# A change to a kernel

A Trainium2 kernel in Tile. Each change is traced through the code before it is run; then its result is given, and at the end why.

## The inputs

The reference program's inputs, by name, type and shape:

~~~text
x: float32 [8, 512, 256]
cond_1024: float32 [8, 256]
mask_BxS_bk1: bool [8, 512]
L0_cond_Wq: float32 [256, 256]
L0_cond_bq: float32 [256]
L0_cond_Wk: float32 [256, 256]
L0_cond_bk: float32 [256]
L0_cond_Wv: float32 [256, 256]
L0_cond_bv: float32 [256]
L0_cond_Wo: float32 [256, 256]
L0_cond_bo: float32 [256]
L0_cond_Wln1: float32 [256, 512]
L0_cond_bln1: float32 [512]
L0_cond_Wln2: float32 [256, 512]
L0_cond_bln2: float32 [512]
L0_cond_W1: float32 [256, 1024]
L0_cond_b1: float32 [1024]
L0_cond_W2: float32 [1024, 256]
L0_cond_b2: float32 [256]
L1_cond_W_mod: float32 [256, 1536]
L1_cond_b_mod: float32 [1536]
L1_cond_W_qkv: float32 [256, 3072]
L1_cond_W_out: float32 [1024, 256]
L1_cond_b_out: float32 [256]
L1_cond_W1: float32 [256, 1024]
L1_cond_b1: float32 [1024]
L1_cond_W2: float32 [1024, 256]
L1_cond_b2: float32 [256]
L2_cond_qkv_w: float32 [768, 256]
L2_cond_qkv_b: float32 [768]
L2_cond_proj_w: float32 [256, 256]
L2_cond_proj_b: float32 [256]
L2_cond_fc1_w: float32 [1024, 256]
L2_cond_fc1_b: float32 [1024]
L2_cond_fc2_w: float32 [256, 1024]
L2_cond_fc2_b: float32 [256]
L2_cond_ada_w: float32 [1536, 256]
L2_cond_ada_b: float32 [1536]
L3_cond_norm1_w: float32 [256]
L3_cond_norm1_b: float32 [256]
L3_cond_norm2_w: float32 [256]
L3_cond_norm2_b: float32 [256]
L3_cond_adaln1_W: float32 [256, 768]
L3_cond_adaln1_b: float32 [768]
L3_cond_adaln2_W: float32 [256, 768]
L3_cond_adaln2_b: float32 [768]
L3_cond_in_proj_W: float32 [256, 1024]
L3_cond_conv_w: float32 [512, 1, 4]
L3_cond_conv_b: float32 [512]
L3_cond_x_proj_W: float32 [512, 80]
L3_cond_dt_proj_W: float32 [16, 512]
L3_cond_dt_proj_b: float32 [512]
L3_cond_A_log: float32 [512, 32]
L3_cond_Dp: float32 [512]
L3_cond_out_proj_W: float32 [512, 256]
L3_cond_w1: float32 [256, 384]
L3_cond_w2: float32 [256, 384]
L3_cond_w3: float32 [384, 256]
~~~

## The kernel

This version passes the check below. Parts that the changes do not touch are left out, as marked.

~~~python
from contextlib import ExitStack
import concourse.bass as bass
import concourse.tile as tile
from concourse import mybir
from concourse._compat import with_exitstack
F32 = mybir.dt.float32
U8 = mybir.dt.uint8
AF = mybir.ActivationFunctionType
ALU = mybir.AluOpType
AX = mybir.AxisListType
PSUM = bass.MemoryType.PSUM
B, L, D = 8, 512, 256
N_STATE, D_IN, DT_RANK = 32, 512, 16
N_Q, N_G = D_IN // 32, N_STATE // 4
NEG = 1.0e9
# ... lines 16 to 21 stand in the diff
    ("bmod0", 8), ("bq0", 4), ("bk0", 4), ("bo0", 2), ("b10", 8), ("b20", 2),
    ("bmod1", 12), ("bo1", 2), ("b11", 8), ("b21", 2),
    ("bmod2", 12), ("bq2", 4), ("bk2", 4), ("bo2", 2), ("b12", 8), ("b22", 2),
    ("bmod3", 12), ("n1w", 2), ("n1b", 2), ("n2w", 2), ("n2b", 2),
    ("convw", 16), ("convb", 4), ("dtb", 4), ("Dp", 4),
]
VEC = {}
for _n, _k in _VECS:
    VEC[_n] = (sum(k for _, k in VEC.values()), _k)
N_VEC = sum(k for _, k in _VECS)
class Cfg:
    def __init__(self, layer, hd, pad, n_groups, eps, gelu, mods):
        self.layer, self.hd, self.pad, self.n_groups = layer, hd, pad, n_groups
        self.hpc = 128 // pad
        self.nh = 4 * self.hpc
        self.qscale = float(hd) ** -0.5
        self.eps, self.gelu = eps, gelu
        self.sh1, self.sc1, self.g1, self.sh2, self.sc2, self.g2 = mods
CFGS = [
    Cfg(0, 16, 32, 1, 1e-5, AF.Gelu, (2, 0, None, 6, 4, None)),
    Cfg(1, 64, 64, 2, 1e-5, AF.Gelu, (0, 2, 4, 6, 8, 10)),
    Cfg(2, 16, 32, 1, 1e-6, AF.Gelu_apprx_tanh, (0, 2, 4, 6, 8, 10)),
]
def run_interleaved(*gens):
# ... lines 46 to 59 stand in the diff
    cpool = ctx.enter_context(tc.tile_pool(name="cpool", bufs=1))
    base = cpool.tile([128, C_BASE], F32, tag="base", name="base")
    nc.sync.dma_start(base, t["cst"][:, 0:C_BASE])
    ident = base[:, C_ID : C_ID + 128]
    mean_w = base[:, C_MEAN : C_MEAN + 128]
    vec = cpool.tile([128, N_VEC], F32, tag="vec", name="vec")
    nc.sync.dma_start(vec, t["vec"])
    eps_t = {}
    for e in (1e-5, 1e-6):
        eps_t[e] = cpool.tile([128, 1], F32, tag=f"eps{e}", name="eps_t")
        nc.vector.memset(eps_t[e], e)
    def vcol(name, i):
        o, k = VEC[name]
        assert i < k
        return vec[:, o + i : o + i + 1]
    dram = ctx.enter_context(tc.tile_pool(name="dram", bufs=1, space=bass.MemoryType.DRAM))
    x_mid = {
        (l, b): dram.tile([D, L], F32, tag=f"xm{l}_{b}", name="x_mid") for l in range(3) for b in range(B)
    }
    modT = []
    for l, n in enumerate((8, 12, 12, 12)):
        modT.append(cpool.tile([128, n, B], F32, tag=f"mod{l}", name="modT"))
    cT = cpool.tile([128, 2, B], F32, tag="cT", name="cT")
    sT = cpool.tile([128, 2, B], F32, tag="sT", name="sT")
    sc3 = [cpool.tile([128, 2, B], F32, tag=f"sc3{i}", name="sc3") for i in range(2)]
    sh3 = [cpool.tile([128, 2, B], F32, tag=f"sh3{i}", name="sh3") for i in range(2)]
    def use_exp_ln(pin=True):
        with tc.high_priority():
# ... lines 88 to 118 stand in the diff
        apool = actx.enter_context(tc.tile_pool(name="apool", bufs=1))
        a2 = actx.enter_context(tc.tile_pool(name="a2", bufs=2))
        ps = actx.enter_context(tc.tile_pool(name="ps", bufs=1, space=PSUM))
        def bank():
            return ps.tile([128, L], F32, tag="s", name="s", bufs=7)
        nc.sync.dma_start(cT, t["cT"].rearrange("(k p) n -> p k n", p=128))
        nc.scalar.activation(sT, cT, AF.Silu)
        use_exp_ln()
        held = {"norm": False, "g": False}
        PASS, DONE = 0, 2
        def passes(n):
            for _ in range(n):
                yield PASS
        def modulation(l):
            n = modT[l].shape[1]
            src = cT if l == 0 else sT
            held["g"] = True
            w = apool.tile([128, 2, n * 128], F32, tag="g", name="wmod")
            for i in range(2):
                cs = slice(i * n * 64, (i + 1) * n * 64)
                (nc.sync if l else nc.scalar).dma_start(
                    w[:, :, cs], t[f"wmod{l}"][:, cs].rearrange("(k p) m -> p k m", p=128)
                )
            yield from passes(6)
            mp = bank()
            for m in range(n):
                for k in range(2):
                    nc.tensor.matmul(
                        mp[:, m * B : (m + 1) * B], w[:, k, m * 128 : (m + 1) * 128], src[:, k, :],
                        start=k == 0, stop=k == 1,
                    )
            held["g"] = False
            o = VEC[f"bmod{l}"][0]
            nc.vector.tensor_tensor(
                modT[l],
                mp[:, 0 : n * B].rearrange("p (m b) -> p m b", b=B),
                vec[:, o : o + n, None].to_broadcast([128, n, B]),
                ALU.add,
            )
            for c0 in (0, 4) if l == 0 else (2, 8):
                nc.vector.tensor_scalar(
                    modT[l][:, c0 : c0 + 2, :], modT[l][:, c0 : c0 + 2, :], 1.0, None, ALU.add
                )
            yield DONE
        def late_modulations():
            for l in range(1, 4):
                yield from modulation(l)
            for i, (w, bias, s0, h0) in enumerate((("n1w", "n1b", 2, 0), ("n2w", "n2b", 8, 6))):
                ow, ob = VEC[w][0], VEC[bias][0]
                bw = vec[:, ow : ow + 2, None].to_broadcast([128, 2, B])
                bb = vec[:, ob : ob + 2, None].to_broadcast([128, 2, B])
                s = modT[3][:, s0 : s0 + 2, :]
                nc.vector.tensor_tensor(sc3[i], s, bw, ALU.mult)
                nc.vector.tensor_tensor(sh3[i], s, bb, ALU.mult)
                nc.vector.tensor_tensor(sh3[i], sh3[i], modT[3][:, h0 : h0 + 2, :], ALU.add)
        x_of = {}
        def load_x(l, b):
            if (l, b) in x_of:
                return
            x = apool.tile([128, 2, L], F32, tag="x", name="x", bufs=5)
            src = x_mid[l - 1, b] if l else t["xT"][:, b * L : (b + 1) * L]
            nc.sync.dma_start(x, src.rearrange("(k p) n -> p k n", p=128))
# ... lines 181 to 184 left out
        def load_attn(cfg, g=0):
            l = cfg.layer
            src = t[f"wqkv{l}"].rearrange("(k p) m -> p k m", p=128)
            w = apool.tile([128, 2, 1536 if l == 1 else 768], F32, tag="wqkv", name="wqkv")
            if l == 1:
                for i in range(3):
                    o = i * 1024 + g * 512
                    nc.sync.dma_start(w[:, :, i * 512 : (i + 1) * 512], src[:, :, o : o + 512])
            else:
                for i in range(2):
                    pad = a2.tile([128, 2, L], F32, tag="p", name="pad", bufs=N_P)
                    nc.sync.dma_start(pad, src[:, :, i * 512 : (i + 1) * 512])
                    for k in range(2):
                        dst = w[:, k, i * 256 : (i + 1) * 256].rearrange("p (h r) -> p h r", r=16)
# ... lines 199 to 216 left out
                w = apool.tile(shape, F32, tag=tag, name="w_" + tag)
# ... lines 218 to 221 left out
        for _ in modulation(0):
# ... lines 223 to 227 left out
        for i, name in enumerate(("bq0", "bk0", "bq2", "bk2")):
            o = VEC[name][0]
            src = vec[:, o : o + 4].rearrange("p (k e) -> p e k", e=2)
            for e in range(2):
                nc.tensor.matmul(
                    bank0[64 * e : 64 * e + 64, 2 * i : 2 * i + 2], pick, src[:, e, :], start=True, stop=True,
                    tile_position=(0, 64 * e),
# ... lines 235 to 269 left out
        def rows(cfg, j):
            return slice(j * cfg.pad, (j + 1) * cfg.pad)
        class Dense:
# ... lines 273 to 276 left out
            def step(self, streams, i=0):
                while len(streams) > i:
                    r = next(streams[i], None)
                    if r is not None:
                        return r
                    streams.pop(i)
                return PASS
            def product(self, share=3):
                self.turn += 1
                late = self.turn % share
                n = PASS if late else self.step(self.preps)
                n = n or self.step(self.posts) or self.step(self.posts, 1)
                return n or (self.step(self.preps) if late else PASS)
# ... lines 290 to 299 left out
        dense = Dense()
        def normed(x, sc, sh, eps, tag):
            if tag == "b":
                yield from passes(2)
            xs = apool.tile([128, L], F32, tag="half" + tag, name="xs")
            nc.gpsimd.tensor_tensor(xs, x[:, 0, :], x[:, 1, :], ALU.add)
            yield from passes(2)
            mu = bank()
            nc.tensor.matmul(mu, mean_w, xs, start=True, stop=True)
            h = apool.tile([128, 2, L], F32, tag="h" + tag, name="h")
            sq = apool.tile([128, 2, L], F32, tag="sq", name="sq")
# ... lines 311 to 316 left out
            var = bank()
# ... lines 318 to 333 left out
        def prep(u):
            cfg, b, l = u.cfg, u.b, u.cfg.layer
            before = units[u.idx - 2] if u.idx > 1 else None
# ... lines 337 to 426 left out
        def attend_q(us):
# ... lines 428 to 440 left out
            def weights(u, it, ss):
# ... lines 442 to 444 left out
                sums = a2.tile([128, 2], F32, tag="sums", name="sums", bufs=4)
# ... lines 446 to 501 left out
        def attend_k(us):
            cfg = us[0].cfg
            steps = [(u, n) for u in us for n in range(16)]
# ... lines 505 to 575 left out
        def residual(cfg, b, m, p, bias, gate):
            x = x_of[cfg.layer, b][:, m, :]
            if gate is not None:
                gate = modT[cfg.layer][:, gate + m, b : b + 1]
# ... lines 580 to 588 left out
        def long_product(w, m, srcs, first=0):
# ... lines 590 to 596 left out
        def post(us):
            u = us[-1]
            cfg, b, l = u.cfg, u.b, u.cfg.layer
            while not u.weighed:
                yield PASS
            if u.b == 0 and l:
                load_out(cfg)
                yield from passes(4)
            wo, w1, w2 = W["wo"], W["w1"], W["w2"]
            if l != 1:
                yield from passes(2)
                p = bank()
                for qt in range(4):
                    nc.tensor.transpose(
                        p[:, qt * 16 : (qt + 1) * 16], u.s16[:, qt * 128 : (qt + 1) * 128], ident[0:16, 0:16]
# ... lines 612 to 615 left out
                nc.gpsimd.tensor_copy(wide, rec[:, :, None].to_broadcast([128, 64, 16]))
# ... lines 617 to 619 left out
                for k in range(2):
                    p = bank()
                    for qt in range(4):
                        nc.tensor.transpose(
                            p[:, qt * 128 : (qt + 1) * 128], wide[:, qt, k * 128 : (k + 1) * 128], ident
                        )
                    nc.vector.tensor_tensor(u.ot[k], u.ot[k], p, ALU.mult)
                    yield 1
                yield PASS
            srcs = [v.ot[c] for v in us for c in sorted(v.ot)]
# ... lines 630 to 633 left out
            mod = modT[l]
            while held["norm"]:
                yield PASS
            held["norm"] = True
            for h in normed(x_of[l, b], col(mod, cfg.sc2, b), col(mod, cfg.sh2, b), cfg.eps, "a"):
                if isinstance(h, int):
                    yield h
            while held["g"]:
                yield PASS
            held["g"] = True
            g = apool.tile([128, 8, L], F32, tag="g", name="g")
            for c in range(8):
                p = plain(w1, c * 128, h, 2)
                if c % 2:
                    nc.scalar.activation(g[:, c, :], p, AF.Identity, bias=vcol(f"b1{l}", c))
                else:
                    nc.vector.tensor_scalar(g[:, c, :], p, vcol(f"b1{l}", c), None, ALU.add)
                yield DONE
            yield PASS
            held["norm"] = False
            nc.scalar.activation(g, g, cfg.gelu)
            use_exp_ln(pin=False)
            dense.want += GELU
            yield from passes(2)
# ... lines 658 to 662 left out
            held["g"] = False
            nc.sync.dma_start(x_mid[l, b].rearrange("(k p) n -> p k n", p=128), x_of.pop((l, b)))
        with tc.manual_schedule(
            engines={
                nc.tensor.engine, nc.vector.engine, nc.scalar.engine, nc.gpsimd.engine, nc.sync.engine
            }
        ):
            dense.preps += [prep(u) for u in units]
            dense.prepared(units[0])
            dense.posts.append(late_modulations())
            for l, cfg in enumerate(CFGS):
                us = [u for u in units if u.cfg is cfg]
                dense.posts += [post(us[i : i + cfg.n_groups]) for i in range(0, len(us), cfg.n_groups)]
                (attend_q if l == 1 else attend_k)(us)
            while dense.posts:
# ... lines 678 to 699 stand in the diff
            nc.scalar.activation(
# ... lines 701 to 845 stand in the diff
        todo = []
        def run_due(turns):
            for i in range(len(todo)):
                todo[i][0] -= turns
            while todo and todo[0][0] <= 0:
                todo.pop(0)[1]()
# ... lines 852 to 972 stand in the diff
    a = {k: np.asarray(v) for k, v in i.items()}
    def pad_heads(w, axis, hd=16, pad=32):
        w = np.moveaxis(w, axis, 0)
        z = np.zeros((w.shape[0] // hd, pad) + w.shape[1:], w.dtype)
        z[:, :hd] = w.reshape((-1, hd) + w.shape[1:])
        return np.moveaxis(z.reshape((-1,) + w.shape[1:]), 0, axis)
    r = {}
    r["xT"] = a["x"].reshape(B * L, D).T
    r["cT"] = a["cond_1024"].T
    r["mask"] = a["mask_BxS_bk1"].reshape(1, B * L)
# ... lines 983 to 994 left out
    r["bv0"] = a["L0_cond_bv"].reshape(1, D)
    r["bv2"] = a["L2_cond_qkv_b"][512:768].reshape(1, D)
# ... lines 997 to 1002 left out
    r["w_in"] = a["L3_cond_in_proj_W"]
    wx = a["L3_cond_x_proj_W"]
    r["w_x"] = np.concatenate([wx[:, DT_RANK:], wx[:, :DT_RANK]], 1)
    r["w_dt"] = a["L3_cond_dt_proj_W"]
    r["A_log"] = a["L3_cond_A_log"]
    r["w_out"] = a["L3_cond_out_proj_W"]
    r["w_g1"], r["w_g2"], r["w_g3"] = a["L3_cond_w1"], a["L3_cond_w2"], a["L3_cond_w3"]
    def head_bias(v, row=None):
        z = pad_heads(v, 0).copy()
        if row is not None:
            z.reshape(16, 32)[:, row] = 1.0
        return z
    conv = a["L3_cond_conv_w"].reshape(4, 128, 4).transpose(1, 0, 2).reshape(128, 16)
    vecs = {
# ... lines 1017 to 1027 left out
        "convb": a["L3_cond_conv_b"], "dtb": a["L3_cond_dt_proj_b"], "Dp": a["L3_cond_Dp"],
    }
    vec = np.zeros((128, N_VEC), f)
    for name, (o, k) in VEC.items():
        vec[:, o : o + k] = conv if name == "convw" else vecs[name].reshape(k, 128).T
    r["vec"] = vec
    c = np.zeros((128, C_END), f)
    c[:, C_ID : C_ID + 128] = np.eye(128)
    c[:, C_MEAN : C_MEAN + 128] = 1.0 / D
# ... lines 1037 to 1044 left out
def kernel(**inputs):
    import numpy as _np
    import concourse.bacc as _bacc
    from concourse.bass_utils import run_bass_kernel_spmd as _run
    nc = _bacc.Bacc("TRN2", target_bir_lowering=False, num_devices=1)
    laid, arrays, args = _layout(inputs), {}, {}
# ... lines 1051 to 1061 left out
~~~

## The check

Each version is built for the chip and then run in the instruction-level simulator with its race detector on. The run must end, and the outputs must be finite and agree with the reference within bounds. A version can fail by a data race, a semaphore race, a deadlock, NaN or inf, wrong values, a read of memory that it has not written, or a refusal by the build. The simulator fills memory that was never written with NaN and refuses most reads of bytes that still belong to an earlier tile. Tile gives a tile its slot at its first write; tiles of one tag take their slots in the order in which the code first writes them, while other ready work may be reordered; a deadlock over slots is found when the kernel is built.

## Change 1, to the kernel above

~~~diff
--- before.py
+++ after.py
@@ -16,6 +16,8 @@
 LEAD, K_RATE, Q_RATE = 6, 3.7, 6.0
 GELU = 4.0
 N_P, N_OT = 4, 11
+N_U, N_UT, N_DT, N_HS = 7, 5, 5, 4
+SUMS_LATE, DIAG, STAGGER, RATE, CREDIT = 3, "AAAA", 2, 4.0, 4.0
 C_ID, C_MEAN, C_EM, C_E32, C_E64 = 0, 128, 256, 384, 896
 C_BASE, C_END = 256, 1408
 _VECS = [
@@ -46,14 +48,6 @@
     live = list(gens)
     while live:
         live = [g for g in live if next(g, "end") != "end"]
-def paced(gen, n, first=0):
-    yield from (None for _ in range(first))
-    turns = 0.0
-    for _ in gen:
-        turns += n
-        while turns >= 1.0:
-            turns -= 1.0
-            yield None
 @with_exitstack
 def dit_mamba_kernel(ctx: ExitStack, tc: tile.TileContext, t, out):
     nc = tc.nc
@@ -88,31 +82,6 @@
             load = nc.scalar.preload_act_table_set("natural_log_exp_and_others")
             if pin:
                 tc.keep_in_program_order(load)
-    def layernorm(x, sc, sh, eps, hpool, tmp, ps, sq_tag="sq", fine=False):
-        mu = ps()
-        for k in range(2):
-            nc.tensor.matmul(mu, mean_w, x[:, k, :], start=k == 0, stop=k == 1)
-        if fine:
-            yield None
-        h = hpool.tile([128, 2, L], F32, tag="h", name="h")
-        nc.vector.tensor_tensor(h, x, mu[:, None, :].to_broadcast([128, 2, L]), ALU.subtract)
-        yield None
-        sq = tmp.tile([128, 2, L], F32, tag=sq_tag, name="sq")
-        nc.scalar.activation(sq, h, AF.Square)
-        if fine:
-            yield None
-        var = ps()
-        for k in range(2):
-            nc.tensor.matmul(var, mean_w, sq[:, k, :], start=k == 0, stop=k == 1)
-        yield None
-        r = tmp.tile([128, L], F32, tag="rstd", name="rstd")
-        nc.scalar.activation(r, var, AF.Ln, bias=eps_t[eps])
-        nc.scalar.activation(r, r, AF.Exp, scale=-0.5)
-        yield None
-        nc.gpsimd.tensor_tensor(h, h, r[:, None, :].to_broadcast([128, 2, L]), ALU.mult)
-        for k in range(2):
-            nc.gpsimd.tensor_scalar(h[:, k, :], h[:, k, :], sc(k), sh(k), ALU.mult, ALU.add)
-        yield h
     def col(tile_, c0, b):
         return lambda k: tile_[:, c0 + k, b : b + 1]
     with ExitStack() as actx:
@@ -678,22 +647,39 @@
                 dense.product()
     with ExitStack() as mctx:
         mp_ = mctx.enter_context(tc.tile_pool(name="mp", bufs=1))
-        m2 = mctx.enter_context(tc.tile_pool(name="m2", bufs=2))
-        mh = mctx.enter_context(tc.tile_pool(name="mh", bufs=1))
         scr = mctx.enter_context(tc.tile_pool(name="scr", bufs=2, space=bass.MemoryType.DRAM))
         ps_m = mctx.enter_context(tc.tile_pool(name="ps_m", bufs=1, space=PSUM))
         def bank():
             return ps_m.tile([128, L], F32, tag="bank", name="bank")
-        def load(name, shape, tag):
-            w = mp_.tile(shape, F32, tag=tag, name="w_" + tag)
-            nc.sync.dma_start(w, t[name].rearrange("(k p) m -> p k m", p=128))
-            return w
-        w_in = load("w_in", [128, 2, 1024], "w_in")
-        w_x = load("w_x", [128, 4, 80], "w_x")
+        conv_s = [scr.tile([128, 8, 128], F32, tag=f"cv{i}", name="conv_s", bufs=1) for i in range(2)]
+        order = ["w_x0", "cv0", "cv1"]
+        for b in range(B):
+            order += ["cv0", "cv1", "w_z0"] + ["w_x0", "cv0", "cv1"] * (b + 1 < B)
+        ring = {}
+        def fetch(name, tag="wp", bufs=2):
+            w = mp_.tile([128, 1024], F32, tag=tag, name="w", bufs=bufs)
+            if name in ("w_x0", "w_z0"):
+                src, k = t["w_in"].rearrange("(k p) m -> p k m", p=128), 2
+                src = src[:, :, 0:D_IN] if name == "w_x0" else src[:, :, D_IN:]
+            elif name[:2] == "cv":
+                src, k = conv_s[int(name[2])], 8
+            else:
+                k = t[name].shape[0] // 128
+                src = t[name].rearrange("(k p) m -> p k m", p=128)
+            m = src.shape[-1]
+            ring[name] = w[:, 0 : k * m].rearrange("p (k m) -> p k m", k=k)
+            nc.sync.dma_start(ring[name], src)
+        def use(name):
+            assert order.pop(0) == name
+            if order:
+                fetch(order[0])
+            return ring[name]
+        w_x = mp_.tile([128, 4, 80], F32, tag="w_x", name="w_x")
+        nc.sync.dma_start(w_x, t["w_x"].rearrange("(k p) m -> p k m", p=128))
         w_dt = mp_.tile([80, D_IN], F32, tag="w_dt", name="w_dt")
         nc.sync.dma_start(w_dt[64:80, :], t["w_dt"])
         negA = mp_.tile([128, N_Q, N_G], F32, tag="negA", name="negA")
-        a_log = mh.tile([128, N_Q, N_STATE], F32, tag="e", name="a_log")
+        a_log = mp_.tile([128, N_Q, N_STATE], F32, tag="lg", name="a_log")
         for n in range(4):
             r = slice(32 * n, 32 * n + 32)
             nc.sync.dma_start(a_log[r, :, :], t["A_log"].rearrange("(q d) s -> d q s", d=32))
@@ -701,145 +687,243 @@
                 negA[r, :, :], a_log.rearrange("p q (g n) -> p q g n", n=4)[r, :, :, n], AF.Exp
             )
         nc.vector.tensor_scalar(negA, negA, -1.0, None, ALU.mult)
-        w_out = load("w_out", [128, 4, D], "w_out")
-        w_g1 = load("w_g1", [128, 2, 384], "w_g1")
-        w_g2 = load("w_g2", [128, 2, 384], "w_g2")
-        w_g3 = load("w_g3", [128, 3, D], "w_g3")
         r32 = mp_.tile([128, 32], F32, tag="r32", name="r32")
         nc.vector.tensor_reduce(r32, ident.rearrange("p (j d) -> p d j", d=32), AX.X, ALU.add)
-        r128 = mp_.tile([128, 4, 32], F32, tag="r128", name="r128")
-        nc.vector.tensor_copy(r128, r32[:, None, :].to_broadcast([128, 4, 32]))
-        r128 = r128.rearrange("p n d -> p (n d)")
-        conv_d = mp_.tile([128, 16, 128], F32, tag="conv_d", name="conv_d")
-        for i in range(16):
-            nc.vector.tensor_scalar(conv_d[:, i, :], ident, vcol("convw", i), None, ALU.mult)
+        eye = mp_.tile([128, 64], F32, tag="eye", name="eye")
+        nc.vector.tensor_tensor(eye, ident[:, 0:64], ident[:, 64:128], ALU.add)
+        for i in range(2):
+            w = mp_.tile([128, 8, 128], F32, tag="wp", name="conv_d", bufs=2)
+            for j in range(8):
+                nc.vector.tensor_scalar(w[:, j, :], ident, vcol("convw", 8 * i + j), None, ALU.mult)
+            nc.sync.dma_start(conv_s[i], w)
         dp_d = mp_.tile([128, 4, 128], F32, tag="dp_d", name="dp_d")
         for c in range(4):
             nc.vector.tensor_scalar(dp_d[:, c, :], ident, vcol("Dp", c), None, ALU.mult)
-        da_t = [ps_m.tile([128, 2, L], F32, tag=f"da{i}", name="da") for i in range(2)]
+        da_t = [mp_.tile([128, 2, L], F32, tag=f"da{i}", name="da") for i in range(3)]
         for da in da_t:
             nc.vector.memset(da[:, 1, 0:1], 0.0)
+        xp = mp_.tile([128, 4, L + 6], F32, tag="xp", name="xp")
+        nc.vector.memset(xp[:, :, 0:3], 0.0)
+        nc.vector.memset(xp[:, :, L + 3 : L + 6], 0.0)
+        fetch(order[0])
+        WAIT, LAST = -1, 100
         st = {}
-        def chunks(n, product, take):
-            for c in range(n):
-                p = product(c)
-                yield
-                take(c, p)
-                yield
-        def dense(w, src, n_k):
-            def product(c):
-                p = bank()
-                for k in range(n_k):
+        n_p = N_G // 2
+        n_k = N_Q * n_p
+        held = [False]
+        n_u, n_ut = [0, 0], [0, 0]
+        def dense(w, src, n_k, c):
+            p = yield from free_bank()
+            for k in range(n_k):
+                if k == 2:
+                    yield 2
+                nc.tensor.matmul(
+                    p, w[:, k, c * 128 : (c + 1) * 128], src[:, k, :], start=k == 0, stop=k == n_k - 1
+                )
+            return p
+        def free_bank():
+            while held[0]:
+                yield WAIT
+            held[0] = True
+            return bank()
+        def taken():
+            held[0] = False
+        def load_x3(b, tag):
+            x = st[tag, b] = mp_.tile([128, 2, L], F32, tag=tag, name=tag)
+            nc.sync.dma_start(x, x_mid[2, b].rearrange("(k p) n -> p k n", p=128))
+        def norm3(x, h, sq, r, sc, sh):
+            mu = yield from free_bank()
+            for k in range(2):
+                nc.tensor.matmul(mu, mean_w, x[:, k, :], start=k == 0, stop=k == 1)
+            yield 2 + LAST
+            nc.vector.tensor_tensor(h, x, mu[:, None, :].to_broadcast([128, 2, L]), ALU.subtract)
+            taken()
+            yield LAST
+            nc.scalar.activation(sq, h, AF.Square)
+            yield LAST
+            var = yield from free_bank()
+            for k in range(2):
+                nc.tensor.matmul(var, mean_w, sq[:, k, :], start=k == 0, stop=k == 1)
+            nc.scalar.activation(r, var, AF.Ln, bias=eps_t[1e-5])
+            taken()
+            nc.scalar.activation(r, r, AF.Exp, scale=-0.5)
+            yield 2 + LAST
+            nc.gpsimd.tensor_tensor(h, h, r[:, None, :].to_broadcast([128, 2, L]), ALU.mult)
+            yield LAST
+            for k in range(2):
+                nc.scalar.activation(h[:, k, :], h[:, k, :], AF.Identity, bias=sh(k), scale=sc(k))
+            yield LAST
+        def gates(b):
+            h = st.pop(("hz", b))
+            zs = mp_.tile([128, 4, L], F32, tag="zs", name="zs")
+            st["zs", b] = zs
+            w = use("w_z0")
+            for c in range(4):
+                p = yield from dense(w, h, 2, c)
+                nc.scalar.copy(zs[:, c, :], p)
+                taken()
+                yield 2
+        def convolve(b, rev):
+            us = st["us"] = []
+            for c in range(4):
+                if c % 2 == 0:
+                    w = use(f"cv{c // 2}")
+                while n_u[0] - n_u[1] >= N_U:
+                    yield WAIT
+                n_u[0] += 1
+                p = yield from free_bank()
+                for k in range(4):
+                    if k == 2:
+                        yield 2
+                    o = 6 - k if rev else k
                     nc.tensor.matmul(
-                        p, w[:, k, c * 128 : (c + 1) * 128], src[:, k, :], start=k == 0, stop=k == n_k - 1
+                        p, w[:, (c % 2) * 4 + k, :], xp[:, c, o : o + L],
+                        start=k == 0, stop=k == 3,
                     )
-                return p
-            return product
+                us.append(mp_.tile([128, L], F32, tag="u", name="u", bufs=N_U))
+                nc.scalar.activation(us[c], p, AF.Identity, bias=vcol("convb", c))
+                taken()
+                yield 2
         def prep3(b, rev):
             if not rev:
-                x = mp_.tile([128, 2, L], F32, tag="x", name="x", bufs=2)
-                nc.sync.dma_start(x, x_mid[2, b].rearrange("(k p) n -> p k n", p=128))
-                st["x", b] = x
-                for h in layernorm(
-                    x, col(sc3[0], 0, b), col(sh3[0], 0, b), 1e-5, mh, mh, bank, "g3", fine=True
-                ):
-                    yield
-                xp = mp_.tile([128, 4, L + 6], F32, tag="xp", name="xp")
-                st["xp"] = xp
-                nc.gpsimd.memset(xp[:, :, 0:3], 0.0)
-                nc.gpsimd.memset(xp[:, :, L + 3 : L + 6], 0.0)
-                zs = m2.tile([128, 4, L], F32, tag="zs", name="zs")
-                st["zs", b] = zs
-                yield from chunks(
-                    8, dense(w_in, h, 2),
-                    lambda c, p: nc.scalar.copy(xp[:, c, 3 : L + 3] if c < 4 else zs[:, c - 4, :], p),
+                h = st["hz", b]
+                r = mp_.tile([128, L], F32, tag="uc", name="rstd")
+                yield from norm3(
+                    h, h, xp[:, 0:2, 3 : L + 3], r, col(sc3[0], 0, b), col(sh3[0], 0, b)
                 )
-            xp = st["xp"]
-            u = m2.tile([128, 4, L], F32, tag="u", name="u")
-            def conv(c):
-                p = bank()
-                for k in range(4):
-                    o = 6 - k if rev else k
-                    nc.tensor.matmul(
-                        p, conv_d[:, c * 4 + k, :], xp[:, c, o : o + L], start=k == 0, stop=k == 3
-                    )
-                return p
-            yield from chunks(
-                4, conv,
-                lambda c, p: nc.scalar.activation(u[:, c, :], p, AF.Identity, bias=vcol("convb", c)),
-            )
-            if not rev:
-                nc.scalar.activation(st["zs", b], st["zs", b], AF.Silu)
-            nc.scalar.activation(u, u, AF.Silu)
-            use_exp_ln()
-            yield
-            p = bank()
+                w = use("w_x0")
+                for c in range(4):
+                    p = yield from dense(w, h, 2, c)
+                    nc.scalar.copy(xp[:, c, 3 : L + 3], p)
+                    taken()
+                    yield 2
+                yield from convolve(b, rev)
+            us = st.pop("us")
+            if rev:
+                zs = st["zs", b]
+                nc.scalar.activation(zs, zs, AF.Silu)
+            for u in us:
+                nc.scalar.activation(u, u, AF.Silu)
+            use_exp_ln(pin=False)
+            yield LAST
+            p = yield from free_bank()
             for c in range(4):
-                nc.tensor.matmul(p[0:80, :], w_x[:, c, :], u[:, c, :], start=c == 0, stop=c == 3)
-            yield
-            bcd = m2.tile([80, L], F32, tag="bcd", name="bcd")
+                if c == 2:
+                    yield 2
+                nc.tensor.matmul(p[0:80, :], w_x[:, c, :], us[c], start=c == 0, stop=c == 3)
+            bcd = mp_.tile([80, L], F32, tag="bcd", name="bcd")
             nc.scalar.copy(bcd, p[0:80, :])
-            bc_s = scr.tile([64, L], F32, tag="bc", name="bc_s")
-            nc.sync.dma_start(bc_s, bcd[0:64, :])
-            yield
-            ud, dt_s, ud_s = [], [], []
-            def step(c):
-                p = bank()
+            taken()
+            c_s = scr.tile([32, L], F32, tag="cs", name="c_s")
+            nc.sync.dma_start(c_s, bcd[32:64, :])
+            yield 2 + LAST
+            p = yield from free_bank()
+            for s in range(4):
+                nc.tensor.transpose(
+                    p[:, 32 * s : 32 * s + 32], bcd[0:32, 128 * s : 128 * s + 128], ident[0:32, 0:32]
+                )
+            bt = mp_.tile([128, 4, 8 * n_p], F32, tag="bt", name="bt", bufs=2)
+            nc.scalar.copy(bt.rearrange("p s n -> p (s n)"), p[:, 0:128])
+            taken()
+            yield 1
+            st["bt", b, rev] = bt
+            uts, dt_s = [], []
+            st["in", b, rev] = us, uts, dt_s, c_s
+            def steps_of(c):
+                p = yield from free_bank()
                 nc.tensor.matmul(
                     p, w_dt[64:80, c * 128 : (c + 1) * 128], bcd[64:80, :], start=True, stop=True
                 )
-                return p
-            p = step(0)
-            yield
-            for c in range(4):
-                e = mh.tile([128, L], F32, tag="e", name="e")
+                e = mp_.tile([128, L], F32, tag="e", name="e", bufs=2)
                 nc.scalar.activation(e, p, AF.Abs, bias=vcol("dtb", c))
-                pos = mh.tile([128, L], F32, tag="pos", name="pos")
-                nc.vector.tensor_scalar(pos, p, vcol("dtb", c), 0.0, ALU.add, ALU.max)
+                dt = mp_.tile([128, L], F32, tag="dt", name="dt", bufs=2)
+                nc.scalar.activation(dt, p, AF.Relu, bias=vcol("dtb", c))
+                taken()
                 nc.scalar.activation(e, e, AF.Exp, scale=-1.0)
-                yield
-                dt = m2.tile([128, L], F32, tag="dt", name="dt")
-                nc.scalar.activation(dt, e, AF.Ln, bias=1.0)
-                d = mh.tile([128, L], F32, tag="d", name="d")
-                nc.vector.tensor_scalar(d, e, 1.0, -1.0, ALU.add, ALU.add)
-                yield
-                nc.gpsimd.tensor_tensor(d, e, d, ALU.subtract)
-                nc.gpsimd.tensor_tensor(d, d, pos, ALU.add)
-                if c < 3:
-                    p = step(c + 1)
-                yield
-                nc.gpsimd.tensor_tensor(dt, dt, d, ALU.add)
-                uc = m2.tile([128, L], F32, tag="ud", name="ud", bufs=8)
-                nc.gpsimd.tensor_tensor(uc, u[:, c, :], dt, ALU.mult)
-                ud.append(uc)
-                for src, dst in ((dt, dt_s), (uc, ud_s)):
-                    dst.append(scr.tile([128, L], F32, tag="du", name="du_s", bufs=16))
-                    nc.sync.dma_start(dst[-1], src)
-                yield
-            st["in", b, rev] = u, ud, dt_s, ud_s, bc_s
-        def post3(b, xs):
+                lg = mp_.tile([128, L], F32, tag="lg", name="lg")
+                nc.scalar.activation(lg, e, AF.Ln, bias=1.0)
+                d = mp_.tile([128, L], F32, tag="d", name="d")
+                nc.scalar.activation(d, e, AF.Identity, bias=1.0)
+                yield 1
+                nc.gpsimd.tensor_tensor(dt, dt, lg, ALU.add)
+                nc.vector.scalar_tensor_tensor(e, d, -1.0, e, ALU.add, ALU.subtract)
+                yield 0
+                nc.vector.tensor_tensor(dt, dt, e, ALU.subtract)
+                dt_s.append(scr.tile([128, L], F32, tag="dt", name="dt_s", bufs=8))
+                nc.sync.dma_start(dt_s[-1], dt)
+                uc = mp_.tile([128, L], F32, tag="uc", name="uc")
+                nc.vector.tensor_tensor(uc, us[c], dt, ALU.mult)
+                yield 0
+                while n_ut[0] - n_ut[1] >= N_UT:
+                    yield WAIT
+                n_ut[0] += 1
+                p = yield from free_bank()
+                for s in range(4):
+                    nc.tensor.transpose(
+                        p[:, 128 * s : 128 * s + 128], uc[:, 128 * s : 128 * s + 128], ident
+                    )
+                ut = mp_.tile([128, 4, 128], F32, tag="ut", name="ut", bufs=N_UT)
+                nc.scalar.copy(ut.rearrange("p s d -> p (s d)"), p)
+                taken()
+                uts.append(ut)
+                yield 1
+            live, c, i = [], 0, 0
+            while live or c < 4:
+                if i % STAGGER == 0 and c < 4:
+                    live.append(steps_of(c))
+                    c += 1
+                cost = 0
+                for g in list(live):
+                    n = next(g, None)
+                    while n == WAIT:
+                        yield WAIT
+                        n = next(g, None)
+                    if n is None:
+                        live.remove(g)
+                    cost += n or 0
+                i += 1
+                yield cost + LAST
+        def project(b, xs):
+            x = st["x", b]
+            for m in range(2):
+                p = yield from dense(ring["w_out"], xs, 4, m)
+                yield 2 + LAST
+                nc.vector.scalar_tensor_tensor(
+                    x[:, m, :], p, modT[3][:, 4 + m, b : b + 1], x[:, m, :], ALU.mult, ALU.add
+                )
+                taken()
+            projected.add(b)
+        def mlp3(b):
             x = st.pop(("x", b))
-            def add(gate):
-                def take(m, p):
-                    nc.vector.scalar_tensor_tensor(
-                        x[:, m, :], p, modT[3][:, gate + m, b : b + 1], x[:, m, :], ALU.mult, ALU.add
-                    )
-                return take
-            yield from chunks(2, dense(w_out, xs, 4), add(4))
-            for h in layernorm(
-                x, col(sc3[1], 0, b), col(sh3[1], 0, b), 1e-5, mh, mh, bank, "g3", fine=True
-            ):
-                yield
-            g = mh.tile([128, 3, L], F32, tag="g3", name="g3")
-            yield from chunks(3, dense(w_g1, h, 2), lambda c, p: nc.scalar.copy(g[:, c, :], p))
+            fetch("w_g1", "wq", 1)
+            h = mp_.tile([128, 2, L], F32, tag="h", name="h")
+            g = mp_.tile([128, 3, L], F32, tag="g3", name="g3")
+            yield from norm3(x, h, g[:, 0:2, :], g[:, 2, :], col(sc3[1], 0, b), col(sh3[1], 0, b))
+            for c in range(3):
+                p = yield from dense(ring["w_g1"], h, 2, c)
+                nc.scalar.copy(g[:, c, :], p)
+                taken()
+                yield 2
+            fetch("w_g2", "wq", 1)
             nc.scalar.activation(g, g, AF.Silu)
-            use_exp_ln()
-            yield
-            yield from chunks(
-                3, dense(w_g2, h, 2),
-                lambda c, p: nc.vector.tensor_tensor(g[:, c, :], g[:, c, :], p, ALU.mult),
-            )
-            yield from chunks(2, dense(w_g3, g, 3), add(10))
+            use_exp_ln(pin=False)
+            yield LAST
+            yield LAST
+            for c in range(3):
+                p = yield from dense(ring["w_g2"], h, 2, c)
+                yield 2 + LAST
+                nc.vector.tensor_tensor(g[:, c, :], g[:, c, :], p, ALU.mult)
+                taken()
+            fetch("w_g3", "wq", 1)
+            yield LAST
+            yield LAST
+            for m in range(2):
+                p = yield from dense(ring["w_g3"], g, 3, m)
+                yield 1 + LAST
+                nc.vector.scalar_tensor_tensor(
+                    x[:, m, :], p, modT[3][:, 10 + m, b : b + 1], x[:, m, :], ALU.mult, ALU.add
+                )
+                taken()
             nc.sync.dma_start(
                 out[:, b * L : (b + 1) * L].rearrange("(k p) n -> p k n", p=128), x
             )
@@ -852,121 +936,206 @@
         def later(turns, fn):
             todo.append([turns, fn])
             todo.sort(key=lambda e: e[0])
-        def recur(b, rev, ys):
-            u, ud, dt_s, ud_s, bc_s = st.pop(("in", b, rev))
-            def spread(q):
-                rep = []
-                for name, s in (("dtr", dt_s), ("ur", ud_s)):
-                    rt = mp_.tile([128, L], F32, tag=name, name=name, bufs=2 if name == "ur" else 3)
-                    src = s[q // 4][32 * (q % 4) : 32 * (q % 4) + 32, :]
-                    for n in range(4):
-                        nc.sync.dma_start(rt[32 * n : 32 * n + 32, :], src)
-                    rep.append(rt)
-                return rep
-            reps = [spread(0)]
-            bs, cs = [], []
-            src = bc_s.rearrange("(i g n) t -> i n g t", i=2, n=4)
-            for gp in range(N_G // 2):
-                for i, dst in ((0, bs), (1, cs)):
-                    w = mp_.tile([128, 2, L], F32, tag=f"bc{i}", name="bc", bufs=4)
-                    for n in range(4):
-                        nc.sync.dma_start(
-                            w[32 * n : 32 * n + 32, :, :],
-                            src[i, n : n + 1, 2 * gp : 2 * gp + 2, :].to_broadcast([32, 2, L]),
-                        )
-                    dst.append(w)
-            reps.append(spread(1))
+        dtr, cs, dg = {}, {}, {}
+        def spread(step, q):
+            if (step, q) in dtr:
+                return
+            dt_s = st[("in",) + step][2]
+            rt = mp_.tile([128, L], F32, tag="dtr", name="dtr", bufs=N_DT)
+            src = dt_s[q // 4][32 * (q % 4) : 32 * (q % 4) + 32, :]
+            for n in range(4):
+                nc.sync.dma_start(rt[32 * n : 32 * n + 32, :], src)
+            dtr[step, q] = rt
+        def spread_c(step, gp):
+            w = mp_.tile([128, 2, L], F32, tag="cs", name="cs", bufs=n_p)
+            src = st[("in",) + step][3].rearrange("(g n) t -> n g t", n=4)
+            for n in range(4):
+                nc.sync.dma_start(
+                    w[32 * n : 32 * n + 32, :, :],
+                    src[n : n + 1, 2 * gp : 2 * gp + 2, :].to_broadcast([32, 2, L]),
+                )
+            cs[step, gp] = w
+        def diagonal(step, gp, s):
+            if s == 0:
+                dg[step, gp] = mp_.tile([128, 4, 8, 64], F32, tag="dg", name="dg", bufs=n_p)
+            bt = st[("bt",) + step]
+            o = dg[step, gp][:, s]
+            if DIAG[s] == "A":
+                for i in range(8):
+                    nc.scalar.activation(
+                        o[:, i, :], eye, AF.Copy, scale=bt[:, s, 8 * gp + i : 8 * gp + i + 1]
+                    )
+            else:
+                (nc.vector if DIAG[s] == "V" else nc.gpsimd).tensor_tensor(
+                    o, eye[:, None, :].to_broadcast([128, 8, 64]),
+                    bt[:, s, 8 * gp : 8 * gp + 8, None].to_broadcast([128, 8, 64]), ALU.mult,
+                )
+        n_pairs, done, projected, credit = [0], set(), set(), [0.0]
+        def recur(step, nxt, ys):
+            b, rev = step
+            us, uts = st[("in",) + step][:2]
+            for q in range(4):
+                spread(step, q)
             def flat(a):
                 a = a.rearrange("p g t -> p (g t)")
                 return a[:, ::-1] if rev else a
-            n_p = N_G // 2
-            n_k = N_Q * n_p
-            hs, yc, up = {}, {}, {}
-            def rows(q):
-                return slice(32 * (q % 4), 32 * (q % 4) + 32)
-            def on_pool(k):
-                return k % n_p == 2 and k // n_p % 4 != 3
-            def widen(q):
-                up[q] = ps_m.tile([128, L], F32, tag="up", name="up", bufs=2)
-                nc.tensor.matmul(up[q], r128[rows(q), :], ud[q // 4][rows(q), :], start=True, stop=True)
-            def inputs(k):
-                q, gp = divmod(k, n_p)
-                hs[k] = mp_.tile([128, 2, L], F32, tag="hs", name="hs", bufs=7)
-                if on_pool(k):
+            hs, yc, bx, da_of = {}, {}, {}, {}
+            def fill(k):
+                c, gp, j = k // 16, k % 16 // 4, k % 4
+                bx[k] = ps_m.tile([128, 2, L], F32, tag="bx", name="bx", bufs=3)
+                d = dg[step, gp]
+                for turn in range(2):
+                    for s in range(4):
+                        for n in range(4):
+                            for r in (turn, 1 - turn):
+                                i = (r + turn) % 2
+                                o = 128 * s + 64 * r
+                                nc.tensor.matmul(
+                                    bx[k][32 * n : 32 * n + 32, i, o : o + 64],
+                                    uts[c][64 * r : 64 * r + 64, s, 32 * j : 32 * j + 32],
+                                    d[64 * r : 64 * r + 64, s, 4 * i + n, :],
+                                    start=True, stop=True, tile_position=(64 * r, 32 * n),
+                                )
+            def decay(k):
+                c, gp, j = k // 16, k % 16 // 4, k % 4
+                da = da_of[k] = da_t[n_pairs[0] % 3]
+                n_pairs[0] += 1
+                for i in range(2):
+                    o = slice(1, L) if i == 1 and not rev else slice(0, L - 1) if i == 0 and rev else slice(0, L)
+                    g = 2 * gp + i
+                    nc.scalar.activation(
+                        da[:, i, o], dtr[step, 4 * c + j][:, o], AF.Exp, scale=negA[:, 4 * c + j, g : g + 1]
+                    )
+            def scan(k):
+                t_, j = divmod(k, 2)
+                if j == 0:
+                    hs[t_] = mp_.tile([128, 2, 2, L], F32, tag="hs", name="hs", bufs=N_HS)
+                h = flat(hs[t_][:, j])
+                da = da_of.pop(k)
+                nc.vector.tensor_tensor_scan(h, flat(da), flat(bx.pop(k)), 0.0, ALU.mult, ALU.add)
+                if k >= n_k - 3:
+                    nc.vector.memset(da[:, 1, 0:1] if rev else da[:, 0, L - 1 : L], 0.0)
+                if j:
                     nc.gpsimd.tensor_tensor(
-                        hs[k], bs[gp], reps[q][1][:, None, :].to_broadcast([128, 2, L]), ALU.mult
+                        hs[t_], hs[t_],
+                        cs[step, k % 16 // 4][:, None, :, :].to_broadcast([128, 2, 2, L]), ALU.mult,
                     )
-                else:
-                    nc.vector.tensor_tensor(hs[k], bs[gp], up[q][:, None, :].to_broadcast([128, 2, L]), ALU.mult)
-            def scan(k):
-                da = da_t[k % 2]
-                nc.vector.tensor_tensor_scan(flat(hs[k]), flat(da), flat(hs[k]), 0.0, ALU.mult, ALU.add)
-                if k >= n_k - 2:
-                    nc.vector.memset(da[:, 1, 0:1] if rev else da[:, 0, L - 1 : L], 0.0)
-                nc.gpsimd.tensor_tensor(hs[k], hs[k], cs[k % n_p], ALU.mult)
             def take(c):
+                assert rev or b == 0 or b - 1 in projected
                 if rev:
                     nc.vector.tensor_tensor(ys[:, c, :], st["zs", b][:, c, :], yc[c], ALU.mult)
                 else:
                     nc.scalar.copy(ys[:, c, :], yc[c])
-            def sums(k):
-                q, gp = divmod(k, n_p)
-                c = q // 4
-                if q % 4 == 0 and gp == 0:
+            def sums(c, gp):
+                credit[0] -= 2
+                if gp == 0:
+                    credit[0] -= 1 + rev
+                    n_u[1] += 1
                     yc[c] = ps_m.tile([128, L], F32, tag="yc", name="yc")
-                    nc.tensor.matmul(yc[c], dp_d[:, c, :], u[:, c, :], start=True, stop=False)
+                    nc.tensor.matmul(yc[c], dp_d[:, c, :], us[c], start=True, stop=False)
                     if rev:
                         nc.tensor.matmul(yc[c], ident, ys[:, c, :], start=False, stop=False)
-                r = rows(q)
-                h = hs.pop(k)
+                t_ = (16 * c + 4 * gp) // 2
+                h = [hs.pop(t_), hs.pop(t_ + 1)]
                 for i in range(2):
-                    nc.tensor.matmul(
-                        yc[c][r, :], r32, h[:, i, :], start=False, stop=gp == n_p - 1 and i == 1,
-                        tile_position=(0, r.start),
-                    )
-                if q % 4 == 3 and gp == n_p - 1:
-                    later(1, lambda: take(c))
+                    for j in range(4):
+                        nc.tensor.matmul(
+                            yc[c][32 * j : 32 * j + 32, :], r32, h[j // 2][:, j % 2, i, :],
+                            start=False, stop=gp == n_p - 1 and i == 1, tile_position=(0, 32 * j),
+                        )
+                if gp == n_p - 1:
+                    later(2, lambda: take(c))
+                    if c == 3:
+                        later(2, lambda: done.add(step))
             for k in range(n_k):
-                q, gp = divmod(k, n_p)
-                if gp == 0:
-                    if q + 2 < N_Q:
-                        reps.append(spread(q + 2))
-                if k == 0:
-                    widen(0)
-                if gp == 1 and q + 1 < N_Q:
-                    widen(q + 1)
-                da = da_t[k % 2]
-                for i in range(2):
-                    o = slice(1, L) if i == 1 and not rev else slice(0, L - 1) if i == 0 and rev else slice(0, L)
-                    g = 2 * gp + i
-                    nc.scalar.activation(da[:, i, o], reps[q][0][:, o], AF.Exp, scale=negA[:, q, g : g + 1])
-                if k not in hs:
-                    inputs(k)
-                if k + 2 < n_k and on_pool(k + 2):
-                    inputs(k + 2)
+                c, gp, j = k // 16, k % 16 // 4, k % 4
                 run_due(1)
-                later(1, lambda k=k: scan(k))
-                later(3, lambda k=k: sums(k))
-                yield
+                if k % 2 == 0:
+                    fill(k)
+                    fill(k + 1)
+                    n_ut[1] += k % 16 == 14
+                    decay(k)
+                    decay(k + 1)
+                later(2, lambda k=k: scan(k))
+                if j == 3:
+                    later(2 + SUMS_LATE, lambda c=c, gp=gp: sums(c, gp))
+                    if c == 3 and nxt:
+                        for s in range(4):
+                            later(1 + s, lambda gp=gp, s=s: diagonal(nxt, gp, s))
+                        later(4, lambda gp=gp: spread_c(nxt, gp))
+                if c < 3:
+                    if k % 16 in (6, 13, 14, 15):
+                        spread(step, 4 * (c + 1) + (6, 13, 14, 15).index(k % 16))
+                elif k % 16 == 13 and nxt and ("in",) + nxt in st and len(st[("in",) + nxt][2]) > 0:
+                    spread(nxt, 0)
+                yield k
         mctx.enter_context(
             tc.manual_schedule(
-                engines={nc.tensor.engine, nc.vector.engine, nc.scalar.engine, nc.gpsimd.engine}
+                engines={
+                    nc.tensor.engine, nc.vector.engine, nc.scalar.engine, nc.gpsimd.engine, nc.sync.engine
+                }
             )
         )
         steps = [(b, rev) for b in range(B) for rev in (False, True)]
+        def before(step):
+            b, rev = step
+            if rev:
+                conv = convolve(b, True)
+                if b:
+                    for _ in range(6):
+                        yield next(conv)
+                    while (b - 1, True) not in done:
+                        yield WAIT
+                yield from conv
+                yield from gates(b)
+                if b + 1 < B:
+                    load_x3(b + 1, "hz")
+            yield from prep3(b, rev)
+        def behind(b, ys):
+            while (b, True) not in done:
+                yield WAIT
+            yield from project(b, ys)
+            yield from mlp3(b)
+            if b + 1 < B:
+                load_x3(b + 1, "x")
+                fetch("w_out", "wq", 1)
+        load_x3(0, "hz")
         run_interleaved(prep3(*steps[0]))
-        after = iter(())
-        for i, (b, rev) in enumerate(steps):
-            if not rev:
-                ys = mp_.tile([128, 4, L], F32, tag="ys", name="ys")
-            streams = [recur(b, rev, ys), paced(after, 1.8, 6)]
-            if i + 1 < len(steps):
-                streams.append(paced(prep3(*steps[i + 1]), 2.0 if steps[i + 1][1] else 1.2))
-            run_interleaved(*streams)
-            after = post3(b, ys) if rev else iter(())
+        for gp in range(n_p):
+            spread_c(steps[0], gp)
+            for s in range(4):
+                diagonal(steps[0], gp, s)
+        ys = mp_.tile([128, 4, L], F32, tag="ys", name="ys")
+        load_x3(0, "x")
+        fetch("w_out", "wq", 1)
+        post = iter(())
+        for i, step in enumerate(steps):
+            b, rev = step
+            nxt = steps[i + 1] if i + 1 < len(steps) else None
+            prep = before(nxt) if nxt else iter(())
+            if b and not rev:
+                for _ in post:
+                    pass
+                post = behind(b - 1, ys)
+            for k in recur(step, nxt, ys):
+                if k % 2 == 0:
+                    credit[0] = min(credit[0] + RATE, CREDIT)
+                    first = b and not rev and b - 1 not in projected
+                    for stream in (post, prep) if first else (prep, post):
+                        for _ in range(2):
+                            cost = next(stream, WAIT) if credit[0] > 0 else WAIT
+                            if cost == WAIT:
+                                break
+                            credit[0] -= cost % LAST
+                            if cost >= LAST:
+                                break
+            for _ in prep:
+                pass
+        for _ in post:
+            pass
         while todo:
             run_due(1)
-        run_interleaved(after)
+        run_interleaved(behind(B - 1, ys))
 def _layout(i):
     import numpy as np
     f = np.float32
~~~

### Trace

1. Hunks in order.
 - Constants: `N_U=7, N_UT=5, N_DT=5, N_HS=4`, pacing values.
 - `paced` and `layernorm` removed.
 - Pools `m2`, `mh` removed. Weights stream through `wp` (2 slots) and `wq` (1). `conv_s` in DRAM. `a_log` shares tag `lg`.
 - `eye` added; `da_t` becomes three SBUF tiles; one persistent `xp`; `held` guards PSUM `bank`; new `norm3`, `gates`, `convolve`, `steps_of`, `project`, `mlp3`.
 - `recur` builds `bx` (PSUM, 3 bufs) by 64×32 tiled matmuls from `uts` and `dg`; tags `dtr`, `cs`, `hs`, `yc`; the sync engine joins the manual schedule; credit-driven driver.

2. PSUM: `bank` 1, `bx` 3×2, `yc` 1, which is 8 of 8 banks. The scan takes `da` from SBUF and `bx` from PSUM, so one PSUM input. The GpSimd operands (`h`, `r`, `dt`, `lg`, `hs`, `cs`) are all SBUF.

3. SBUF per partition, in KiB: wp 8, wq 4, w_dt 2, lg 2, dp_d 2, da 12, hz 4, x 4, uc 2, zs 8, u 14, bcd 2, bt 1, e 4, dt 4, d 2, ut 10, h 4, g3 6, dtr 10, cs 16, dg 32, hs 32, ys 8. That is 193 KiB = 197632 B. Adding w_x 1280, negA 512, r32 128, eye 256, xp 8288 gives 208096. The printed `cpool` tiles add 1024+544+64+1408+128+256 = 3424, total 211520. The Trainium skill, "SBUF — State Buffer", gives about 208 KiB = 212992 usable. About 1,300 B remain. Any `cpool` tile in omitted lines cannot be counted.

4. Weight ring. The calls run `w_x0, cv0, cv1` in `prep3(0,False)`, then `cv0, cv1, w_z0` in `before((0,True))`, then `w_x0, cv0, cv1`, matching `order`. `use` fetches the next name into the slot of the previous one, whose matmuls are already emitted. Widths: `w_out` 4×256, `w_g1` 2×384, `w_g3` 3×256, `cv` 8×128, all at most 1024. Each `wq` fetch follows the last reader of the previous weight.

5. Values of `fill`. `eye[p,t]` is 1 where p mod 64 = t. `dg[p,s,i,:] = eye·bt[p,s,8gp+i]`. So `bx[32n+d,i,128s+64r+t]` = `ut[64r+t,s,32j+d]`·B[8gp+4i+n]. The state is 4g+n with g=2gp+i, the same as in `negA` and in `c_s` read as `(g n)`. Turn 0 writes (r0,i0),(r1,i1); turn 1 writes (r1,i0),(r0,i1). Every column is written once with `start=True, stop=True`, so cleared bits cost nothing.

6. Do two row tiles collide in one bank of `bx`? The Trainium skill, "PSUM — Partial Sum Buffer", warns that writes from different row tiles into one bank and quadrant at once collide. Within a turn, adjacent matmuls of different r go to different banks. At the turn boundary for n=0: matmul 24 is tile (0,0) into bank 0, 25 is tile (64,0) into bank 1, 32 is tile (64,0) into bank 0, 33 is tile (0,0) into bank 1. The Trainium skill, "TensorE: Matmul & The Clock Gate", states that matmuls start and end in program order. Matmul 32 reloads the array tile that 25 used, and 25 ends after 24; 33 starts after 32. The adjacent pair 31, 32 shares row tile 64. `for r in (turn, 1 - turn)` produces this chain. No semaphore backs it, so this stays a possible fault and not a certain one.

7. `da` and `bx` rotation. `scan(k)` runs at k+2. At even k, `run_due(1)` emits `scan(k-2)` first; `decay(k)` reuses the tile of k-3 (scanned at k-1) and `decay(k+1)` that of k-2. The same holds for the three `bx` slots. At the step change, old scans 61, 62, 63 run at k=63, new 0 and new 1, and each zeroes the seam column for the next direction. New decays 0, 1, 2 follow on those tiles and skip that column. First trip: `da[:,1,0:1]` is memset and the rest is written by `decay`.

8. Other slots.
 - `dtr`: q4 takes the fifth slot at k=6; q5 at k=13 replaces q0, last read by `decay(12)`; q6 and q7 follow `decay(14)`, `decay(15)`; q8 at k=22 replaces q3.
 - `hs`: `sums` at 4m+8 frees tiles 2m, 2m+1; tile 2m+4 is first written at 4m+10.
 - `yc`: `take(c)` at 16c+22, next `start=True` at 16c+24.
 - `dg`: gp=0 last read in `fill` at k=50, rewritten at 52..55; gp=3 rewritten at new k=0..3, read at 12.
 - `cs`: gp=0 last read at k=53, reloaded at 55.
 Every release is emitted before the write that needs it.

9. `steps_of` with `STAGGER=2`: chunk c writes `e, dt, lg, d` at i=2c, reads `lg, d` at 2c+1, writes `uc` at 2c+2, reads it at 2c+3. Single slots for `lg, d, uc` and two for `e, dt` suffice. The result is relu + ln(1+e) − ((d−1)−e), the old formula. `norm3` borrows `xp[:,0:2,3:L+3]` after the reverse convolution and leaves the pads intact; `g[:,2,:]` is read as `r` before the copies overwrite it.

10. Can the driver stall or hit a missing key? Forward step with b≥1, turn t at k=2t. `done` arrives at k=6. `prep` gives its 6 yields by t3 and releases the bank. The fourth `u` waits for `sums(0,0)` at k=8. `project` runs t4–t6, so `projected` is set at k=12, before the assert in `take(0)` at k=22. The convolution ends at t8, gates at t11, and `bt` exists at t13, ahead of the first `diagonal` at k=52. `steps_of` needs 11 turns, plus `n_ut` releases at k=14, 30, 46 and a few turns of `post` holding the bank, and ends near t26 of 32. So `for _ in prep: pass` finds `prep` exhausted and never spins on `held`. In a reverse step `bt` comes after 6 norm turns, 12 products and about 4 more turns, near t19.

11. Single-slot carriers. `zs` is rewritten by `gates(b)` only after `(b-1,True) in done`, queued behind the last `take`. `hz` is reloaded after `gates` reads it; `x` after the output DMA. In a forward step `ys[:,c]` is overwritten only after `project`. Whether `AF.Copy` takes a pointer scale, the Trainium skill does not say beyond ACTIVATE accepting per-partition scales.

12. No certain fault was found. The possible ones rank as the unsemaphored row-tile change in `fill`, then the SBUF margin of about 1,300 B. The riskiest new access is the `bx` write at the turn boundary, closed by `for r in (turn, 1 - turn)` with `i = (r + turn) % 2`. The version is expected to pass.

Verdict before the run: it passes the check (chance of passing: 64 in 100).

### Result

The version failed with a data race.

~~~text
PsumBankConflict: PSUM bank conflict (core 0): PE WRITE(bx_23958) and the earlier PE WRITE(bx_23958) both use PSUM bank 1, partitions 0-31, and nothing orders them: the earlier instruction is PE instruction #10001 and engine PE is only synchronized with PE instructions through #9976. PSUM collision: two Tensor Engine matmuls from different row tiles (stationary operands at SBUF partitions 0 and 64, tiling mode 64x32) write the same PSUM bank quadrant (partitions 0-31 and 0-31) without ordering. The PE array runs different row tiles of one tiling mode concurrently; on trn2 this is NRT error 1004 (PSUM_COLLISION) at 4 or more fp32 columns per matmul and silently wrong sums at 1-2 columns.
Prior Instruction I-23983 :  PE Matmult wait:S[Activation_49]>=2225 out=[dt.float32@bx_23958_set+384:[[1024, 32], [1, 64]]] in=[dt.float32@dg_23786_set+1536:[[2048, 64], [1, 64]], dt.float32@ut_23715_set+384:[[512, 64], [1, 32]]] start_tensor_calc=True stop_tensor_calc=True tile_size=(64, 32) tile_position=(0, 0) 
Current Instruction I-23991 :  PE Matmult out=[dt.float32@bx_23958_set+64:[[1024, 32], [1, 64]]] in=[dt.float32@dg_23786_set+131072:[[2048, 64], [1, 64]], dt.float32@ut_23715_set+32768:[[512, 64], [1, 32]]] start_tensor_calc=True stop_tensor_calc=True tile_size=(64, 32) tile_position=(64, 0) 
~~~

## Trying a fix

Step 6 found it. The two writes to bx_23958 are its matmuls 24 (+384, `s=3`, tile (0,0)) and 32 (+64, `s=0`, tile (64,0)), in the bank of `i=0`, and synchronization stops at #9976. The repair tried here puts a semaphore-backed chain between the turns.

~~~diff
--- before.py
+++ after.py
@@ -986,4 +986,6 @@
                 d = dg[step, gp]
                 for turn in range(2):
+                    if turn:
+                        nc.scalar.copy(bx[k][:, 0, 64:65], bx[k][:, 1, 448:449])
                     for s in range(4):
                         for n in range(4):
~~~

The copy reads column 448 of `i=1`, which turn 0's last four `r=1` matmuls write, and writes column 64 of `i=0`, which turn 1's first matmul overwrites. TensorE therefore waits for ScalarE, and ScalarE for all of turn 0. The placeholder values vanish before the scan, and no slot or space is added. The remaining risks are a detector that ignores the chain through ScalarE, or a later fault that this stop hid. Chance of passing: 82 in 100.

The patched version passed the check.

The run confirms that ordering turn 1 behind turn 0 in `fill` removes the reported conflict, and no second fault showed; the patched version was not run on a chip. It cures the fault: the `nc.scalar.copy` makes TensorE wait for ScalarE, and ScalarE for turn 0. The bank assignment, tiling and slots stay. It gives up the overlap of the two turns, across all quadrants and both halves, and adds one ScalarE instruction per `fill`. The copied column 64 of `i=0` is overwritten by turn 1's first four `r=1` matmuls, 32 partitions each, and not by its first matmul alone. In the printed lines no other PSUM tile is written from two row tiles.

## Why change 1 failed

The rule is in the Trainium skill, "PSUM — Partial Sum Buffer": software must synchronise writes from different row tiles of one tiling mode into one bank and quadrant, even at disjoint columns. Queue order between two matmuls is not that synchronisation.

Before the change, `widen` gave each `up` tile one matmul, so one row tile, and `sums` wrote `yc` at row position 0 only.

A chip is exposed too: that page reports error 1004 at four or more fp32 columns, and these matmuls write 64. Whether this pair overlaps on silicon is not run.

The trace in hindsight. Step 6 named the reported pair (its "bank 0" is half i=0, physical bank 1 in the message), then excused it: "Matmul 32 reloads the array tile that 25 used, and 25 ends after 24". It assumed the reload waits for 25 to finish. The Trainium skill, "TensorE: Matmul & The Clock Gate", says weight loads can go to a background buffer ahead of running matmuls, and that tiled matmuls overlap while starting and ending in order.

The step itself conceded "No semaphore backs it". `i = (r + turn) % 2` puts two row tiles into each bank of a `bx` tile on every `fill`, so the missing order was certain. Step 12 then wrongly called that same line the one that closes the risk.

The second concern, the SBUF margin of about 1,300 B, was no fault: the build accepted it, and the patched version adds no SBUF tile.

To carry over. When tiled matmuls with different row positions write one PSUM tile, list for each bank and quadrant the row tiles that write it. More than one of the same tiling mode, with only TensorE queue order between them, is a bank conflict even at disjoint columns and several instructions apart.
